# A change to a kernel

A Trainium2 kernel in raw Bass. Each change is traced through the code before it is run; then its result is given, and at the end why.

## The inputs

The reference program's inputs, by name, type and shape:

~~~text
L0_attn_x: float32 [2, 1024, 256]
L0_attn_weight_qkv: float32 [3072, 256]
L0_attn_weight_proj: float32 [256, 2048]
L0_ffn_SU_ug: float32 [256]
L0_ffn_SU_dp: float32 [1024]
L0_ffn_Wscale_ug: float32 [2048]
L0_ffn_Wscale_dp: float32 [256]
L0_ffn_W_up: float32 [1024, 256]
L0_ffn_W_gate: float32 [1024, 256]
L0_ffn_W_down: float32 [256, 1024]
L0_c: float32 [2, 256]
L0_wmod: float32 [256, 1536]
~~~

## The kernel

This version passes the check below. Parts that the changes do not touch are left out, as marked.

~~~python
import numpy as np
import concourse.bass as bass
from concourse import mybir
from contextlib import ExitStack
F32 = mybir.dt.float32
F32R = mybir.dt.float32r
ALU = mybir.AluOpType
ACT = mybir.ActivationFunctionType
AX = mybir.AxisListType
P = 128
B, SEQ, HID = 2, 1024, 256
NKV, QPG, D = 4, 4, 128
INTER = 1024
KH = HID // P
NT = SEQ // P
NM = INTER // P
CH = 512
CT = CH // P
NC_B = SEQ // CH
LP = 2
NP = NT // LP
GW = (QPG + 2) * D
SCALE = float(D) ** -0.5
EPS = 1e-5
MASKED = -1e30
# ... lines 26 to 32 stand in the diff
UNITS, MOVED = [], []
for (big, small), order in zip(WINDOWS, ORDER):
    for n, kind in enumerate(order):
        UNITS.append((small, order[:n].count("s")) if kind == "s" else (big, n - order[:n].count("s")))
        if kind == "x":
            MOVED.append(len(UNITS) - 1)
NU = len(UNITS)
LAST = {i: max(n for n, u in enumerate(UNITS) if u[0] == i) for i in range(NT)}
SCORED = [i for pair in WINDOWS for i in pair]
FINISHED = [i for big, small in WINDOWS for i in (small, big)]
SA, CA, GA, SB, CB, GB = range(6)
QS = [[("q", h, half) for h in range(QPG)] for half in range(2)]
# ... lines 45 to 48 left out
def moved(t, n):
    return n in MOVED and (t + 1 < TURNS or UNITS[n][0] > 5)
def group_units(i):
    return [j for row, j in (UNITS[n] for n in MOVED) if row == i]
def chunks(t):
    return CHUNKS_LATER if t else CHUNKS_FIRST
def window(i):
    return min(i, NT - 1 - i)
CHUNKS_AT = (3, 3, 3, 3)
def walk():
    def scores(t, i):
        return [(t, "S", i, h) for h in range(QPG)]
    s7 = scores(0, NT - 1)
    out = [(0, "C", 0, 0), (0, "C", 1, 0), (0, "L0", 0, 0), (0, "C", 2, 0), (0, "LH0", 0, 0), (0, "C", 3, 0), (0, "M", 0, 0)]
    out += [(0, "C", c, 0) for c in (4, 5, 6)] + [(0, "G", 0, 0), (0, "C", 7, 0), (0, "WM", 0, 0), (0, "WP", 0, 0)]
    for h in range(QPG):
        out += [(0, "C", 8 + h, 0), s7[h]]
    for t in range(TURNS):
        s0, s6 = scores(t, 0), scores(t, NT - 2)
        rest = [(t - 1, "Y", i, 0) for i in WINDOWS[-1][::-1]] if t else []
        turns7 = [(t, "X", NT - 1, h) for h in range(QPG)]
# ... lines 70 to 72 left out
        def value():
            n = behind.pop(0)
            out.append((t, "V", n, 0))
            if due and due[0][0] == 1:
                out.append((t, "Y", due.pop(0)[1], 0))
            for row in due:
                row[0] -= 1
            if n == LAST[UNITS[n][0]]:
                due.append([3 if n >= NU - 3 else 2, UNITS[n][0]])
        for p, pair in enumerate(WINDOWS):
            units = [n for n, u in enumerate(UNITS) if u[0] in pair]
            fill, squares = [[] for _ in units], [[] for _ in units]
            if t + 1 < TURNS and 0 < p + 1 < NW or t + 1 == TURNS and p == 0:
                for h, k in enumerate((3, 4, 5, 7) if p == 0 < t else (4, 5, 6, 8) if p == 0 else (3, 4, 5, 6)):
                    squares[k].append((t, "X", WINDOWS[p + 1][0], h))
            elif t + 1 < TURNS:
                squares[7].append((t + 1, "X", NT - 1, 0))
                squares[8].append((t + 1, "X", NT - 1, 1))
            if t == p == 0:
                squares[0] += turns7[:2]
                squares[1] += turns7[2:]
            if p + 1 < NW:
                for k, item in enumerate([item for i in WINDOWS[p + 1] for item in scores(t, i)][p == 0 and t > 0:]):
                    fill[k + (p == 0) * (1 if not t else (k > 1) + (k > 2))].append(item)
            elif t + 1 < TURNS:
                left = [(t + 1, "C", c, 0) for c in range(NC)]
                for k, many in enumerate(CHUNKS_AT):
                    fill[k] += left[:many]
                    del left[:many]
# ... lines 102 to 112 stand in the diff
            if t + 1 == TURNS and p == 3:
                fill[0].append((t, "B", 0, 0))
                fill[4].append((t, "B", 1, 0))
            if t + 1 == TURNS and p == 3:
                fill[5].append((t, "H", 0, 0))
            for n, extra, square in zip(units, fill, squares):
                if n + 1 < NU and moved(t, n + 1):
                    out.append((t, "E", n + 1, 0))
                out += extra[:1] + ([] if moved(t, n) else [(t, "T", n, 0)]) + extra[1:]
                behind.append(n)
# ... lines 123 to 125 left out
        while behind:
            if len(behind) == LAG and t + 1 < TURNS:
# ... lines 128 to 130 left out
        assert [i for _, i in due] == list(WINDOWS[-1][::-1])
    return out + [(TURNS - 1, "Y", i, 0) for i in WINDOWS[-1][::-1]]
WALK = walk()
TRANSPOSED = [(t, n) for t, what, n, _ in WALK if what == "T"]
ENTERED = [(t, n) for t, what, n, _ in WALK if what == "E"]
SQUARED = [(t, i, h) for t, what, i, h in WALK if what == "X"]
GROUPS = list(dict.fromkeys((t, i) for t, i, _ in SQUARED))
assert GROUPS == list(dict.fromkeys((t, UNITS[n][0]) for t, n in ENTERED))
TURNED = [(t, what, k) for t, what, n, _ in WALK for k in {"T": (n,), "VT": (0, 1), "L": (0,)}.get(what, ())]
PIECES = [0, 1, 4, 5, 2, 3]
FIRST = [("P", 0), ("P", 1), ("G", 0), ("P", 2), ("G", 1), ("D", 0), ("P", 3), ("G", 2), ("D", 1), ("P", 4), ("G", 3),
         ("D", 2), ("P", 5), ("G", 4), ("D", 3), ("L", 0), ("G", 5), ("D", 4), ("L", 1), ("G", 6), ("D", 5), ("L", 2),
         ("G", 7), ("L", 3), ("D", 6)]
# ... lines 144 to 146 left out
def build(nc, x_in, wqkv, wproj, wmod, c_cols, wug, wdn, su_ug, su_dp, ws_ug, ws_dp, ident_in, mask_in, had_in, out, spill):
    ctx = ExitStack()
    with ctx:
        def sb(name, shape, dt=F32):
            return ctx.enter_context(nc.sbuf_tensor(name, shape, dt))
        def sem(name):
            return ctx.enter_context(nc.semaphore(name))
        x = sb("x", [P, B * NT, HID])
        h_hi = sb("h_hi", [P, KH, B * SEQ], F32R)
        h_lo = sb("h_lo", [P, KH, B * SEQ], F32R)
        q_hi = sb("q_hi", [P, QPG, SEQ], F32R)
        q_lo = sb("q_lo", [P, QPG, SEQ], F32R)
        k_hi = sb("k_hi", [P, SEQ], F32R)
        k_lo = sb("k_lo", [P, SEQ], F32R)
        v_hi = sb("v_hi", [P, NT, D], F32R)
        v_lo = sb("v_lo", [P, NT, D], F32R)
        prob = sb("prob", [P, 2, QPG, SEQ + P])
        pt_hi = sb("pt_hi", [P, 4, CH], F32R)
        pt_lo = sb("pt_lo", [P, 4, CH], F32R)
        o_hi = sb("o_hi", [P, 2, CH], F32R)
        o_lo = sb("o_lo", [P, 2, CH], F32R)
        w_raw = sb("w_raw", [P, KH, GW])
        w_hi = sb("w_hi", [P, KH, GW], F32R)
        w_lo = sb("w_lo", [P, KH, GW], F32R)
# ... lines 171 to 173 left out
        raw_down = sb("raw_down", [P, NM * HID])
        blocks = sb("blocks", [P, GROUP * CH])
# ... lines 176 to 181 left out
        ident = sb("ident", [P, P])
# ... lines 183 to 199 left out
        def part(start, *shape):
            size = int(np.prod(shape))
            names = "abcd"[:len(shape)]
            return flat[:, start:start + size].rearrange(
# ... lines 204 to 206 left out
        xhat = [xhat0, part(0, LP, HID)]
        h32 = [h320, part(512, KH, LP * P)]
        wmod_sb = part(1024, KH, 6 * HID)
        scb = part(1024 + KH * 6 * HID, KH, B, P)
# ... lines 211 to 213 left out
        raw += [raw_down[:, n * KH * CH:(n + 1) * KH * CH].rearrange("p (k n) -> p k n", k=KH) for n in range(2)]
        raw_dn = raw_down[:, :].rearrange("p (a k o n) -> p a k o n", a=2, k=KH, o=2)
# ... lines 216 to 218 left out
        raw_hi = [w_hi[:, :, 0:CH], o_hi[:, :, :]]
        raw_lo = [w_lo[:, :, 0:CH], o_lo[:, :, :]]
# ... lines 221 to 224 left out
        g_hi, g_lo = pt_hi, pt_lo
        psum = [ctx.enter_context(nc.psum_tensor(f"ps{n}", [P, 2 * CH], F32)) for n in range(4)]
        S = [psum[0], psum[1]]
        T = [psum[2][:, 0:CH], psum[2][:, CH:2 * CH]]
        X = [psum[3][:, 0:CH], psum[3][:, CH:2 * CH]]
        O = [X[(window(i) + (i < CT)) % 2] for i in range(NT)]
        x_in_s = [sem(f"x_loaded{c}") for c in range(NC_B)] + [sem("x_loaded_rest")]
        x_first_s = [sem(f"x_first_loaded{g}") for g in range(2)]
        c_s, ident_s, small_s = sem("c_loaded"), sem("ident_loaded"), sem("small_loaded")
        wmod_s = [sem(f"wmod_loaded{n}") for n in range(2)]
        wraw_s = sem("w_raw_loaded")
        wpraw_s = sem("wp_raw_loaded")
        consts, mods_read = sem("constants_made"), sem("modulations_read")
        silu_e = sem("mod_exp")
        silu_c = sem("mod_silu")
        mod_mm = sem("mod_multiplied")
        mod_ok, gate_ok = sem("mod_ready"), sem("gate_ready")
        dve_self = sem("dve_self")
        pool_self = sem("pool_self")
        w_hi_s, wp_scaled, wp_hi_s = sem("w_hi_done"), sem("wp_scaled"), sem("wp_hi_done")
        w_first_s, w_key_s = sem("w_first_hi_done"), sem("w_key_ready")
        dve_gate, act_gate, pool_gate = sem("dve_gate"), sem("act_gate"), sem("pool_gate")
        ln = [{k: sem(f"ln{r}_{k}") for k in ("stats", "aggr", "vare", "rstd", "xhat", "tr", "h32", "hi", "lo")} for r in range(3)]
        LN_SLOTS = [2, 1, 1]
        qkv_done, qkv_hi, qkv_lo = sem("qkv_done"), sem("qkv_hi"), sem("qkv_lo")
        vt_done, vtr_done, v_hi_s, v_lo_s = sem("vt_done"), sem("vtr_done"), sem("v_hi_done"), sem("v_lo_done")
# ... lines 251 to 258 stand in the diff
        raw_s = [sem(f"raw_loaded{n}") for n in range(5)]
        had_s, fly_s = sem("had_loaded"), sem("butterflies")
        rhi_s, rlo_s, fmm_s, fhi_s, wf_ok = (sem("raw_hi_done"), sem("raw_lo_done"), sem("hadamard_done"),
                                             sem("wf_hi"), sem("wf_ready"))
        rlo0_s, rhi1_s = sem("raw_lo_first_done"), sem("raw_hi_second_done")
        gu_s, silu_s, g32_s, ghi_s, g_ok = sem("gate_up_done"), sem("silu_done"), sem("g32_done"), sem("g_hi_done"), sem("g_ready")
        dn_s, scaled_s, fin_s, out_s = sem("down_done"), sem("down_scaled"), sem("out_ready"), [sem(f"out_stored{a}") for a in range(KH)]
        PER_PE = {qkv_done: 12, vtr_done: 2, s_done: 32, pv_done: NU, y_done: NT}
        PER_ACT = {qkv_hi: 10, vt_done: 2, v_hi_s: 2, exp_done: 32, oh_done: NT}
        PER_DVE = {qkv_lo: 10, v_lo_s: 2, max_done: 32, ol_done: NT, add_done: NT}
        PER_POOL = {prob_done: 32, rinv_done: 32}
        per = {s.name: n for d in (PER_PE, PER_ACT, PER_DVE, PER_POOL) for s, n in d.items()}
        def this(s, t, k):
            return (t + 1) * per[s.name] + k
        def bank(t, c):
            if t == 0 and c >= 8:
                return X[c % 2]
            return S[c % 4 // 2][:, c % 2 * CH:(c % 2 + 1) * CH]
        def nth(t, c):
            return len([x for x in chunks(t)[:c] if (x[0] == "v") == (chunks(t)[c][0] == "v")]) + 1
        def transposed(t, n):
            return TRANSPOSED.index((t, n)) + 1
        def entered(t, n):
# ... lines 282 to 300 stand in the diff
            m = TURNED.index((t, what, n)) - 2
            if m < 0:
                return ln[0]["lo"], NP + LN_SLOTS[0]
            t, what, n = TURNED[m]
            if what == "T":
                return ptl_done, transposed(t, n)
            if what == "VT":
                return v_lo_s, this(v_lo_s, t, n + 1)
            return ln[1]["h32"], t + 2
        def evicted(t, c):
            s = vt_done if chunks(t)[c][0] == "v" else qkv_lo
            return s, this(s, t, nth(t, c))
        def scored(i, h):
            return SCORED.index(i) * QPG + h + 1
        def place(i):
            return window(i) % 2 * 2 + (i < CT)
        def row(i, h, start=0, stop=None):
            at = (NT - i) * P if i < CT else 0
            return prob[:, window(i) % 2, h, at + start:at + ((i + 1) * P if stop is None else stop)]
        def out_slot(i):
            return FINISHED.index(i) % 2
        def score_banks(i, h):
            at = 0 if halves(i)[0] == 2 else h // 2 * CH
            return S[h % 2][:, at:at + halves(i)[0] * CH]
        def ln_step(r, b, g, slot):
            if r == 1:
                return b * NKV + g, b * -NT + g * LP + NT, b * -1 + 1, b
            n = g * LN_SLOTS[r] + slot
            return n, r // 2 * NT + n * LP, r // 2, r // 2
        W = [X if n == 1 else T for n in range(len(PIECES))]
        def g_slot(m):
            return 2 if m == NM - 1 else m % 2
        def ln_bank(r, b, g, slot):
            if r == 1:
                return ring(b * NKV + g, "L")
            return T[g % 2] if r == 2 else T[slot]
        block = ctx.enter_context(nc.Block())
        @block.sync
        def _(sp):
            for a in range(KH):
                sp.sem_inc(out_s[a], 16)
            def load_x(c):
                sp.dma_start(x[:, c * CT:(c + 1) * CT, :],
                             x_in[c * CT:(c + 1) * CT, :, :].rearrange("t p n -> p t n")).then_inc(x_in_s[min(c, NC_B)], 16)
            def load_wmod(n):
                part_n = slice((0, 2, 6)[n] * HID, (0, 2, 6)[n + 1] * HID)
                sp.dma_start(wmod_sb[:, :, part_n], wmod[:, part_n].rearrange("(k p) n -> p k n", p=P)).then_inc(wmod_s[n], 16)
            sp.dma_start(sc[:, 0, :, :], c_cols).then_inc(c_s, 16)
            for g in range(2):
                sp.dma_start(x[:, g * LP:(g + 1) * LP, :],
                             x_in[g * LP:(g + 1) * LP, :, :].rearrange("t p n -> p t n")).then_inc(x_first_s[g], 16)
                if g == 0:
                    load_wmod(0)
            sp.dma_start(w_raw[:, :, :], wqkv[0, :, :].rearrange("p (k n) -> p k n", k=KH)).then_inc(wraw_s, 16)
            load_x(1)
            load_wmod(1)
            sp.dma_start(mask_f[:, :], mask_in).then_inc(small_s, 16)
            def load_wp(t):
                sp.wait_ge(wp_ready, t + 1)
# ... lines 360 to 391 stand in the diff
            for n in range(4):
                done = [m for m, (i, j) in enumerate(UNITS) if window(i) % 2 == n // 2]
                sp.wait_ge(t_done, transposed(TURNS - 1, done[-1]))
                sp.dma_start(raw[n], wug[n, :, :].rearrange("p (k n) -> p k n", k=KH)).then_inc(raw_s[n], 16)
            with sp.Fori(0, B * NC_B) as c:
                for a in range(KH):
                    sp.wait_ge(fin_s, c * KH + a + 1)
                    sp.dma_start(out[bass.ds(c * CT + 2 * a, 2), :, :].rearrange("t p n -> p t n"),
                                 o_out[:, 2 * a:2 * a + 2, :]).then_inc(out_s[a], 16)
            for a in range(KH):
                sp.wait_ge(out_s[a], 16 * (B * NC_B + 1))
        @block.gpsimd
        def _(pool):
            g_ = nc.gpsimd
# ... lines 406 to 408 left out
            g_.memset(mone[:, :], -1.0)
            g_.memset(mhalf[:, :], -0.5).then_inc(pool_self, 1)
            def ln_rstd(r, b, g, slot):
                n = ln_step(r, b, g, slot)[0]
                pool.wait_ge(ln[r]["vare"], n + 1)
                g_.tensor_tensor(rstd[:, slot, :], vare[:, slot, :], mhalf[:, :], ALU.pow).then_inc(ln[r]["rstd"], 1)
            def ln_low(r, b, g, slot):
                n, block, _, _ = ln_step(r, b, g, slot)
                pool.wait_ge(ln[r]["hi"], n + LN_SLOTS[r] + 1)
                at = bass.ds(block * P, LP * P)
                g_.tensor_tensor(h_lo[:, :, at], h32[slot][:, :, :], h_hi[:, :, at].bitcast(F32), ALU.subtract).then_inc(ln[r]["lo"], 1)
            def split_w():
                g_.tensor_scalar(w_hi[:, :, :], w_raw[:, :, :], 1.0, 1.0, ALU.mult, ALU.mult).then_inc(w_hi_s, 1)
# ... lines 422 to 429 left out
            def butterfly(stage):
                w = raw_dn
                if stage == 0:
                    pool.wait_ge(raw_s[4], 16)
                    g_.tensor_tensor(sum_dn, w[:, :, :, 0, :], w[:, :, :, 1, :], ALU.add)
                    g_.tensor_tensor(dif_dn, w[:, :, :, 0, :], w[:, :, :, 1, :], ALU.subtract).then_inc(fly_s, 1)
                else:
                    pool.wait_ge(fly_s, 1)
                    for one, z in enumerate((sum_dn, dif_dn)):
                        g_.tensor_tensor(w[:, 0, :, one, :], z[:, 0, :, :], z[:, 1, :, :], ALU.add)
                        last = g_.tensor_tensor(w[:, 1, :, one, :], z[:, 0, :, :], z[:, 1, :, :], ALU.subtract)
                    last.then_inc(fly_s, 1)
            def scale_wp(t):
                pool.wait_ge(gate_ok, 1)
                pool.wait_ge(wpraw_s, (t + 1) * 16)
                g_.tensor_tensor(wp_raw[:, :, :], wp_raw[:, :, :],
                                 ga_row[:, t // NKV:t // NKV + 1, :].to_broadcast([P, QPG, HID]), ALU.mult).then_inc(wp_scaled, 1)
            def split_wp(t):
                pool.wait_ge(y_done, this(y_done, t, 0))
                pool.wait_ge(wp_scaled, t + 1)
                pool.sem_inc(pool_gate, 1)
                g_.tensor_scalar(wp_hi[:, :, :], wp_raw[:, :, :], 1.0, 1.0, ALU.mult, ALU.mult).then_inc(wp_hi_s, 1)
                pool.wait_ge(wp_hi_s, t + 1)
                g_.tensor_tensor(wp_lo[:, :, :], wp_raw[:, :, :], wp_hi[:, :, :].bitcast(F32), ALU.subtract).then_inc(wp_ready, 1)
            def normalise(t, i, h):
                e = scored(i, h)
                at = place(i)
                pool.wait_ge(exp_done, this(exp_done, t, e))
                g_.tensor_tensor(rinv[:, at, h:h + 1], rsum[:, at, h:h + 1], mone[:, :], ALU.pow).then_inc(rinv_done, 1)
                pool.wait_ge(rinv_done, this(rinv_done, t, e))
                pool.sem_inc(pool_gate, 1)
                g_.tensor_scalar(row(i, h), row(i, h), rinv[:, at, h:h + 1], 1.0, ALU.mult, ALU.mult).then_inc(prob_done, 1)
            for t, what, n, h in WALK:
                if what == "LF":
# ... lines 464 to 478 stand in the diff
                    scale_wp(t)
                if what == "WP":
                    split_wp(t)
            def raw_high(n):
                if n >= 2:
                    pool.wait_ge(fmm_s, (n - 1) * KH)
                g_.tensor_scalar(raw_hi[n % 2], raw[PIECES[n]], 1.0, 1.0, ALU.mult, ALU.mult).then_inc(rhi_s, 1)
            pool.wait_ge(raw_s[0], 16)
            raw_high(0)
            pool.wait_ge(rhi_s, 1)
            g_.tensor_tensor(raw_lo[0], raw[0], raw_hi[0].bitcast(F32), ALU.subtract).then_inc(rlo0_s, 1)
# ... lines 490 to 500 left out
        def _(act):
            a_ = nc.scalar
# ... lines 503 to 507 left out
            act.dma_start(ident[:, :], ident_in).then_inc(ident_s, 16)
            act.wait_ge(c_s, 16)
            a_.activation(sc[:, 1, :, :], sc[:, 0, :, :], ACT.Exp, scale=-1.0).then_inc(silu_e, 1)
# ... lines 511 to 514 left out
            def ln_modulate(r, b, g, slot):
# ... lines 516 to 518 left out
                act.wait_ge(ln[r]["tr"], n + LN_SLOTS[r] + 1)
                for k in range(KH):
                    last = a_.activation(h32[slot][:, k, :], ln_bank(r, b, g, slot)[:, k * LP * P:(k + 1) * LP * P], ACT.Identity,
# ... lines 522 to 524 left out
            act.wait_ge(wraw_s, 16)
            a_.activation(w_hi[:, :, :], w_raw[:, :, :], ACT.Copy).then_inc(w_first_s, 1)
# ... lines 527 to 529 left out
            def v_high(t):
                for n in range(2):
                    act.wait_ge(vtr_done, this(vtr_done, t, n + 1))
                    a_.activation(v_hi[:, 4 * n:4 * n + 4, :].rearrange("p j d -> p (j d)"), ring(t, "VT", n), ACT.Copy).then_inc(v_hi_s, 1)
            def chunk(t, c):
                what, h, half = chunks(t)[c]
                act.wait_ge(qkv_done, this(qkv_done, t, c + 1))
                span = slice(half * CH, (half + 1) * CH)
                if what == "v":
                    a_.activation(vt[:, span], bank(t, c), ACT.Copy).then_inc(vt_done, 1)
                elif what == "k":
                    a_.activation(k_hi[:, span], bank(t, c), ACT.Copy).then_inc(qkv_hi, 1)
                else:
                    a_.activation(q_hi[:, h, span], bank(t, c), ACT.Copy, scale=SCALE).then_inc(qkv_hi, 1)
            waiting = []
            def exps():
                while waiting:
                    t, i, h = waiting.pop(0)
                    nb, w = halves(i)
                    act.wait_ge(max_done, this(max_done, t, scored(i, h)))
                    a_.activation(row(i, h).rearrange("p (a n) -> p a n", a=nb),
# ... lines 551 to 553 left out
            for t, what, n, h in WALK:
# ... lines 555 to 565 left out
                if what == "L":
                    exps()
                    ln_modulate(1, t // NKV, t % NKV, 0)
                if what == "S":
                    exps()
                    waiting.append((t, n, h))
                if what == "T":
                    act.wait_ge(t_done, transposed(t, n))
                    a_.activation(pt_hi[:, n % 4, :], ring(t, "T", n), ACT.Copy).then_inc(pth_done, 1)
                    exps()
                if what == "E":
                    act.wait_ge(pv_done, this(pv_done, t, n - 3))
                    act.wait_ge(*landed(t, UNITS[n][0]))
                    a_.activation(by_head(pt_hi, n), swapped_tile(n), ACT.Copy).then_inc(eh_done, 1)
                    exps()
                if what == "V" and moved(t, n + LAG):
                    exps()
                if what == "V" and n == LAST[UNITS[n][0]]:
                    i = UNITS[n][0]
                    act.wait_ge(pv_done, this(pv_done, t, n + 1))
                    a_.activation(o_hi[:, out_slot(i), :], O[i], ACT.Copy).then_inc(oh_done, 1)
            act.wait_ge(small_s, 5 * 16)
            a_.activation(sc[:, 1, :, :], sc[:, 0, :, :], ACT.Silu)
            act.wait_ge(raw_s[1], 16)
            act.wait_ge(y_done, (TURNS + 1) * NT)
            a_.activation(raw_hi[1], raw[1], ACT.Copy).then_inc(rhi1_s, 1)
            def weights_high(n):
                piece = PIECES[n]
                for k in range(KH):
                    act.wait_ge(fmm_s, n * KH + k + 1)
                    if piece < 4:
                        a_.activation(wu_hi[:, k, piece * CH:(piece + 1) * CH], W[n][k], ACT.Identity,
                                      scale=su_u[:, k:k + 1]).then_inc(fhi_s, 1)
                    else:
                        for one in range(2):
                            m = 2 * (piece - 4) + one
                            last = a_.activation(wd_hi[k][:, m, :], W[n][k][:, one * HID:(one + 1) * HID],
                                                 ACT.Identity, scale=su_d[:, 4 * k + m:4 * k + m + 1])
                        last.then_inc(fhi_s, 1)
            def gate(c, m):
                act.wait_ge(g32_s, c * NM + m + 1)
                act.wait_ge(gu_s, c * NM + m + 1)
                a_.activation(silu[:, m % 2, :], S[m % 2][:, 0:CH], ACT.Silu,
                              scale=ws_u[:, NM + m:NM + m + 1]).then_inc(silu_s, 1)
            for what, n in FIRST:
# ... lines 611 to 614 left out
                if what == "L":
# ... lines 616 to 620 left out
        def _(dve):
# ... lines 622 to 655 left out
            def ln_normalise(r, b, g, slot):
                s = ln[r]
                n, block, _, _ = ln_step(r, b, g, slot)
                dve.wait_ge(s["tr"], n + 1)
# ... lines 660 to 668 left out
            def ln_low(r, b, g, slot):
                n, block, _, _ = ln_step(r, b, g, slot)
                dve.wait_ge(ln[r]["hi"], n + LN_SLOTS[r] + 1)
                at = slice(block * P, (block + LP) * P)
                v_.tensor_tensor(h_lo[:, :, at], h32[slot][:, :, :], h_hi[:, :, at].bitcast(F32), ALU.subtract).then_inc(ln[r]["lo"], 1)
# ... lines 674 to 682 left out
            for slot in range(2):
                ln_high(0, 0, 0, slot)
                ln_low(0, 0, 0, slot)
                if slot == 0:
                    at = slice(QPG * D, (QPG + 1) * D)
                    v_.tensor_tensor(w_lo[:, :, at], w_raw[:, :, at], w_hi[:, :, at].bitcast(F32), ALU.subtract).then_inc(w_key_s, 1)
            for at in (slice(0, QPG * D), slice((QPG + 1) * D, GW)):
                last = v_.tensor_tensor(w_lo[:, :, at], w_raw[:, :, at], w_hi[:, :, at].bitcast(F32), ALU.subtract)
            last.then_inc(w_ready, 1)
# ... lines 692 to 696 left out
            def modulations():
# ... lines 698 to 700 left out
                v_.tensor_copy(cols[:, SB:CB + 1, :, :],
                               T[1][:, SB * KH * B:(CB + 1) * KH * B].rearrange("p (v k b) -> p v k b", v=2, k=KH)).then_inc(mods_read, 1)
# ... lines 703 to 707 left out
            def gate_down(k):
# ... lines 709 to 716 left out
                if k == 4:
                    link(v_.tensor_tensor(gb_row[:, :, :], gb_row[:, :, :], ws_row[:, :].unsqueeze(1).to_broadcast([P, B, HID]),
                                          ALU.mult))
            def chunk(t, c):
                what, h, half = chunks(t)[c]
                span = slice(half * CH, (half + 1) * CH)
                dve.wait_ge(qkv_hi, this(qkv_hi, t, nth(t, c)))
                if what == "k":
                    v_.tensor_tensor(k_lo[:, span], bank(t, c), k_hi[:, span].bitcast(F32), ALU.subtract).then_inc(qkv_lo, 1)
                else:
                    v_.scalar_tensor_tensor(q_lo[:, h, span], bank(t, c), SCALE, q_hi[:, h, span].bitcast(F32),
                                            ALU.mult, ALU.subtract).then_inc(qkv_lo, 1)
            def v_low(t):
                for n in range(2):
                    dve.wait_ge(v_hi_s, this(v_hi_s, t, n + 1))
                    v_.tensor_tensor(v_lo[:, 4 * n:4 * n + 4, :].rearrange("p j d -> p (j d)"), ring(t, "VT", n),
                                     v_hi[:, 4 * n:4 * n + 4, :].rearrange("p j d -> p (j d)").bitcast(F32),
                                     ALU.subtract).then_inc(v_lo_s, 1)
            for t, what, n, h in WALK:
# ... lines 736 to 738 left out
                    modulations()
                if what == "LH0":
                    for slot in range(2):
                        ln_high(0, 0, 1, slot)
                        ln_low(0, 0, 1, slot)
                if what == "H":
                    dve.wait_ge(had_s, 16)
                    for a in range(2):
                        last = v_.tensor_copy(had_r[a], had_f[:, a, :])
# ... lines 748 to 767 stand in the diff
                    v_low(t)
                if what == "LF":
                    dve.wait_ge(x_in_s[2], (B - 1) * NC_B * 16)
                    dve.wait_ge(add_done, this(add_done, t, 0))
                    ln_front(1, t // NKV, t % NKV, 0)
                if what == "LN":
                    ln_normalise(1, t // NKV, t % NKV, 0)
                if what == "LH":
                    ln_high(1, t // NKV, t % NKV, 0)
                if what == "S":
                    nb, w = halves(n)
                    dve.wait_ge(s_done, this(s_done, t, scored(n, h)))
                    scores = score_banks(n, h).rearrange("p (a n) -> p a n", a=nb)[:, :, 0:w]
                    late = mask_f[:, SEQ - nb * w:SEQ].rearrange("p (a n) -> p a n", a=nb)
                    v_.tensor_tensor_reduce(scores, scores, late, -1.0, 3.0e38, ALU.add, ALU.min,
                                            nmax[:, place(n), h:h + 1]).then_inc(max_done, 1)
                if what == "T":
                    dve.wait_ge(pth_done, transposed(t, n))
                    v_.tensor_tensor(pt_lo[:, n % 4, :], ring(t, "T", n), pt_hi[:, n % 4, :].bitcast(F32),
                                     ALU.subtract).then_inc(ptl_done, 1)
                if what == "V" and n == LAST[UNITS[n][0]]:
                    i = UNITS[n][0]
                    dve.wait_ge(oh_done, this(oh_done, t, FINISHED.index(i) + 1))
                    v_.tensor_tensor(o_lo[:, out_slot(i), :], O[i], o_hi[:, out_slot(i), :].bitcast(F32),
                                     ALU.subtract).then_inc(ol_done, 1)
                if what == "Y":
                    dve.wait_ge(y_done, this(y_done, t, FINISHED.index(n) + 1))
                    tile = x[:, t // NKV * NT + n, :]
                    v_.tensor_tensor(tile, O[n][:, 0:HID], tile, ALU.add).then_inc(add_done, 1)
            def raw_low(n):
                if n == 1:
                    dve.wait_ge(rhi1_s, 1)
                else:
                    dve.wait_ge(rhi_s, n)
                v_.tensor_tensor(raw_lo[n % 2], raw[PIECES[n]], raw_hi[n % 2].bitcast(F32), ALU.subtract).then_inc(rlo_s, 1)
            def weights_low(n):
                piece = PIECES[n]
                for k in range(KH):
                    dve.wait_ge(fhi_s, n * KH + k + 1)
                    if piece < 4:
                        at = slice(piece * CH, (piece + 1) * CH)
                        v_.scalar_tensor_tensor(wu_lo[:, k, at], W[n][k], su_u[:, k:k + 1], wu_hi[:, k, at].bitcast(F32),
                                                ALU.mult, ALU.subtract).then_inc(wf_ok, 1)
                    else:
                        for one in range(2):
                            m = 2 * (piece - 4) + one
                            last = v_.scalar_tensor_tensor(wd_lo[k][:, m, :], W[n][k][:, one * HID:(one + 1) * HID],
                                                           su_d[:, 4 * k + m:4 * k + m + 1], wd_hi[k][:, m, :].bitcast(F32),
                                                           ALU.mult, ALU.subtract)
                        last.then_inc(wf_ok, 1)
            raw_low(1)
            def gated(c, m):
# ... lines 820 to 825 left out
                v_.tensor_tensor(g_lo[:, g_slot(m), :], g32[:, m % 2, :], g_hi[:, g_slot(m), :].bitcast(F32),
                                 ALU.subtract).then_inc(g_ok, 1)
            def scale_out(c):
                for a in range(KH):
                    dve.wait_ge(dn_s, c * KH + a + 1)
                    v_.tensor_tensor(scaled[:, 2 * a:2 * a + 2, :], X[a].rearrange("p (j n) -> p j n", j=2),
                                     gb_row[:, bass.ds(c // NC_B, 1), :].to_broadcast([P, 2, HID]), ALU.mult).then_inc(scaled_s, 1)
# ... lines 833 to 865 left out
        def _(pe):
            mm, tr = nc.tensor.matmul, nc.tensor.transpose
            for s, n in PER_PE.items():
                pe.sem_inc(s, n)
            def three(dst, w_h, w_l, r_h, r_l, start, stop):
                mm(dst, w_h, r_h, start=start, stop=False)
                mm(dst, w_h, r_l, start=False, stop=False)
                return mm(dst, w_l, r_h, start=False, stop=stop)
            for r, slots in enumerate(LN_SLOTS):
                pe.sem_inc(ln[r]["tr"], slots)
# ... lines 876 to 881 left out
            def ln_transpose(r, b, g, slot):
# ... lines 883 to 892 left out
                last.then_inc(ln[r]["tr"], 1)
# ... lines 894 to 912 left out
            def chunk(t, c):
                what, h, half = chunks(t)[c]
                if t == c == 0:
                    pe.wait_ge(w_key_s, 1)
                if c == (0 if t else 1):
                    pe.wait_ge(w_ready, t + 1)
                if c == 0:
                    pe.wait_ge(exp_done, this(exp_done, t, 0))
# ... lines 921 to 927 left out
                at = {"q": h, "k": QPG, "v": QPG + 1}[what] * D
                start = t // NKV * SEQ + half * CH
                for k in range(KH):
                    last = three(bank(t, c), w_hi[:, k, at:at + D], w_lo[:, k, at:at + D],
                                 h_hi[:, k, start:start + CH], h_lo[:, k, start:start + CH], k == 0, k == KH - 1)
                last.then_inc(qkv_done, 1)
            def v_transpose(t):
                for n in range(2):
                    pe.wait_ge(*ring_free(t, "VT", n))
                    pe.wait_ge(vt_done, this(vt_done, t, n + 1))
                    for j in range(4):
                        last = tr(ring(t, "VT", n)[:, j * P:(j + 1) * P], vt[:, (4 * n + j) * P:(4 * n + j + 1) * P], ident[:, :])
                    last.then_inc(vtr_done, 1)
            for t, what, n, h in WALK:
# ... lines 942 to 950 left out
                if what == "L":
                    pe.wait_ge(*ring_free(t, "L"))
                    ln_transpose(1, t // NKV, t % NKV, 0)
                if what == "S":
# ... lines 955 to 958 left out
                    elif e <= QPG and not t:
                        pe.wait_ge(*evicted(t, e + 5))
                    if e > 2:
                        pe.wait_ge(exp_done, this(exp_done, t, e - 2 if n >= CT or h < 2 else e - 4))
                    nb, w = halves(n)
                    wide = max(w, 2 * P)
                    q_at = slice(n * P, (n + 1) * P)
# ... lines 966 to 971 left out
                           start=False, stop=False)
                    for a in range(nb):
                        last = mm(dst[:, a * CH:a * CH + wide], q_lo[:, h, q_at], k_hi[:, a * w:a * w + wide],
                                  start=False, stop=True)
                    last.then_inc(s_done, 1)
                if what == "T":
                    i, j = UNITS[n]
                    pe.wait_ge(*ring_free(t, "T", n))
# ... lines 980 to 986 stand in the diff
                    p = window(i)
                    if j == 0 and t == p == 0:
                        pe.wait_ge(*evicted(t, NC - 2 if i >= CT else NC - 1))
                    elif j == 0 and i >= CT:
                        pe.wait_ge(add_done, this(add_done, t, 2 * p - 1))
                    elif j == 0:
                        pe.wait_ge(add_done, this(add_done, t, 2 * p))
# ... lines 994 to 1000 stand in the diff
                          j == 0, j == i).then_inc(pv_done, 1)
                if what == "Y":
                    f = FINISHED.index(n) + 1
                    if f == 1:
# ... lines 1005 to 1012 stand in the diff
                if n == 0:
                    pe.wait_ge(ptl_done, len(TRANSPOSED))
                    pe.wait_ge(consts, 1)
                    pe.wait_ge(rlo0_s, 1)
                else:
                    if n > 1:
                        pe.wait_ge(wf_ok, KH * n)
                    pe.wait_ge(rlo_s, n)
# ... lines 1021 to 1028 left out
            def gate_up(c, m):
                pe.wait_ge(g32_s, c * NM + m + 1)
                at = m // 2 * CH + m % 2 * P
                for a in (0, 1):
                    for k in range(KH):
                        col = at + (0 if a else 2 * P)
                        last = three(S[m % 2][:, a * CH:(a + 1) * CH], wu_hi[:, k, col:col + P], wu_lo[:, k, col:col + P],
# ... lines 1036 to 1038 left out
            def down(c, m):
# ... lines 1040 to 1042 left out
                for tile in range(CT):
                    at = slice(tile * P, (tile + 1) * P)
                    last = three(X[tile // 2][:, tile % 2 * HID:(tile % 2 + 1) * HID],
                                 g_hi[:, g_slot(m), at], g_lo[:, g_slot(m), at],
# ... lines 1047 to 1049 left out
            for what, n in FIRST:
                if what == "P":
                    weights(n)
                if what == "G":
                    if n == 0:
                        pe.wait_ge(ln[1]["lo"], TURNS + LN_SLOTS[1])
                    if n % 2 == 0:
                        pe.wait_ge(wf_ok, KH * (PIECES.index(n // 2) + 1))
                    gate_up(0, n)
                if what == "D":
                    if n in (0, 2):
                        pe.wait_ge(wf_ok, KH * (PIECES.index(4 + n // 2) + 1))
# ... lines 1062 to 1077 left out
def kernel(**inputs):
# ... lines 1079 to 1106 left out
    for name, a in arrays.items():
        a = np.ascontiguousarray(a)
        feed[f"in_{name}"] = a
        args.append(nc.dram_tensor(f"in_{name}", a.shape, mybir.dt.from_np(a.dtype), kind="ExternalInput").ap())
    args.append(nc.dram_tensor("out_y", (B * NT, P, HID), F32, kind="ExternalOutput").ap())
    args.append(nc.dram_tensor("spill", (2, P, GROUP * CH), F32, kind="Internal").ap())
# ... lines 1113 to 1115 left out
~~~

## The check

Each version is built for the chip and then run in the instruction-level simulator with its race detector on. The run must end, and the outputs must be finite and agree with the reference within bounds. A version can fail by a data race, a semaphore race, a deadlock, NaN or inf, wrong values, a read of memory that it has not written, or a refusal by the build. The simulator fills memory that was never written with NaN and refuses most reads of bytes that still belong to an earlier tile.

## Change 1, to the kernel above

~~~diff
--- before.py
+++ after.py
@@ -26,7 +26,7 @@
 TURNS = B * NKV
 NW = NT // 2
 WINDOWS = [(NT - 1 - p, p) for p in range(NW)]
-ORDER = ("bbbsbbxxx", "bbbsxsxxx", "bbbssxsxx", "bbbssxssx")
+ORDER = ("bbbsbbxxx", "bbbssxxxx", "bbbssxsxx", "bbbssxssx")
 QB = 32
 NB = P // QB
 GROUP = 4
@@ -102,11 +102,15 @@
                 for h, item in enumerate(scores(t + 1, NT - 1) + scores(t + 1, 0)[:1]):
                     fill[len(CHUNKS_AT) + h].append(item)
                 fill[1].append((t + 1, "WM", 0, 0))
-            if p == 1:
-                for k, what in ((0, "LF"), (3, "LN"), (5, "L"), (6, "LH"), (7, "LL")):
+            if p == 2:
+                for k, what in ((0, "LF"), (2, "LN"), (3, "L"), (4, "LH"), (5, "LL")):
                     fill[k].append((t, what, 0, 0))
-            if p == 2 and t + 1 < TURNS:
+            if p == 1 and t == 0:
                 fill[3].append((t, "W", 0, 0))
+            if p == 3 and t + 2 < TURNS:
+                fill[4].append((t + 1, "WH", 0, 0))
+                for k in range(3):
+                    squares[5 + k].append((t + 1, "WL", k, 0))
             if p == 3 and t == 1:
                 for k in range(5):
                     fill[k + 3].append((t, "GB", k, 0))
@@ -251,8 +255,10 @@
         s_done, max_done, exp_done = sem("scores_done"), sem("max_done"), sem("exp_done")
         rinv_done, prob_done = sem("rinv_done"), sem("prob_done")
         t_done, pth_done, ptl_done = sem("transposed"), sem("pt_hi_done"), sem("pt_lo_done")
-        block_done, spill_s, swap_s = sem("blocks_turned"), [sem(f"blocks_spilled{n}") for n in range(2)], [sem(f"blocks_swapped{n}") for n in range(2)]
-        eh_done, el_done = sem("swapped_hi_done"), sem("swapped_lo_done")
+        block_done = sem("blocks_turned")
+        spill_s = [[sem(f"blocks_spilled{n}{half}") for half in range(2)] for n in range(2)]
+        swap_s = [sem(f"blocks_swapped{n}") for n in range(2)]
+        eh_done, el_dve, el_pool = sem("swapped_hi_done"), sem("swapped_lo_by_vector"), sem("swapped_lo_by_pool")
         pv_done, oh_done, ol_done = sem("pv_done"), sem("o_hi_done"), sem("o_lo_done")
         y_done, add_done = sem("y_done"), sem("x_added")
         w_ready, wp_ready = sem("w_ready"), sem("wp_ready")
@@ -282,19 +288,29 @@
             return ENTERED.index((t, n)) + 1
         def squared(t, i, h):
             return SQUARED.index((t, i, h)) + 1
-        def spilled(t, i):
+        def spilled(t, i, half):
             g = GROUPS.index((t, i))
-            return spill_s[g % 2], (g // 2 + 1) * 16
+            return spill_s[g % 2][half], (g // 2 + 1) * 16
         def landed(t, i):
             g = GROUPS.index((t, i))
-            return swap_s[g % 2], (g // 2 + 1) * 16 * NB
+            return swap_s[g % 2], (g // 2 + 1) * 16 * NB * 2
+        def on_pool(n):
+            return MOVED.index(n) % 2 == 0
+        def low_done(t, n):
+            mine = [(u, m) for u, m in ENTERED if on_pool(m) == on_pool(n)]
+            return el_pool if on_pool(n) else el_dve, mine.index((t, n)) + 1
+        def half_of(tile, i, half):
+            size = len(group_units(i)) * 2 * P
+            return tile[:, half * size:(half + 1) * size]
         def swapped_tile(n):
             i, j = UNITS[n]
             mine = group_units(i)
-            tile = raw_down[:, 0:len(mine) * CH].rearrange("p (a j h q) -> p a j h q", a=NB, j=len(mine), h=QPG)
-            return tile[:, :, mine.index(j), :, :].rearrange("p a h q -> p h a q")
+            tile = raw_down[:, 0:len(mine) * CH].rearrange("p (z a j n) -> p z a j n", z=2, a=NB, j=len(mine))
+            return tile[:, :, :, mine.index(j), :]
         def by_head(pt, n):
-            return pt[:, n % 4, :].rearrange("p (h a q) -> p h a q", h=QPG, a=NB)
+            return pt[:, n % 4, :].rearrange("p (z a n) -> p z a n", z=2, a=NB)
+        def of_head(columns, h):
+            return columns.rearrange("p (z a h q) -> p z h a q", z=2, a=NB, h=2)[:, h // 2, h % 2, :, :]
         def ring(t, what, n=0):
             return T[TURNED.index((t, what, n)) % 2]
         def ring_free(t, what, n=0):
@@ -360,32 +376,40 @@
                 sp.dma_start(wp_raw[:, :, :],
                              wproj[t % NKV, :, :].rearrange("p (h n) -> p h n", h=QPG)).then_inc(wpraw_s, 16)
             def swap_blocks(t, i):
-                g, size = GROUPS.index((t, i)), len(group_units(i))
-                sp.wait_ge(block_done, squared(t, i, QPG - 1))
-                sp.dma_start(spill[g % 2, :, 0:size * CH], blocks[:, 0:size * CH]).then_inc(spill_s[g % 2], 16)
-                sp.wait_ge(*spilled(t, i))
+                g, size = GROUPS.index((t, i)), len(group_units(i)) * QB * 2
+                for half in range(2):
+                    sp.wait_ge(block_done, squared(t, i, 2 * half + 1))
+                    sp.dma_start(half_of(spill[g % 2, :, :], i, half),
+                                 half_of(blocks[:, :], i, half)).then_inc(spill_s[g % 2][half], 16)
                 if g:
                     t_of, i_of = GROUPS[g - 1]
-                    sp.wait_ge(el_done, max(entered(t_of, n) for n in MOVED if UNITS[n][0] == i_of))
-                for kb in range(NB):
-                    sp.dma_start(raw_down[kb * QB:(kb + 1) * QB, 0:size * CH].rearrange("p (a n) -> p a n", a=NB),
-                                 spill[g % 2, :, kb * size * P:(kb + 1) * size * P].rearrange(
-                                     "(a p) n -> p a n", a=NB)).then_inc(swap_s[g % 2], 16)
+                    for n in [n for n in MOVED if UNITS[n][0] == i_of][-2:]:
+                        sp.wait_ge(*low_done(t_of, n))
+                for half in range(2):
+                    sp.wait_ge(*spilled(t, i, half))
+                    for kb in range(NB):
+                        sp.dma_start(half_of(raw_down[kb * QB:(kb + 1) * QB, :], i, half).rearrange("p (a n) -> p a n", a=NB),
+                                     half_of(spill[g % 2, :, :], i, half)[:, kb * size:(kb + 1) * size].rearrange(
+                                         "(a p) n -> p a n", a=NB)).then_inc(swap_s[g % 2], 16)
+            def load_w(t):
+                sp.dma_start(w_raw[:, :, :], wqkv[t % NKV, :, :].rearrange("p (k n) -> p k n", k=KH)).then_inc(wraw_s, 16)
             load_wp(0)
             load_x(2)
             load_x(3)
+            sp.wait_ge(w_ready, 1)
+            load_w(1)
             for t in range(TURNS):
                 swap_blocks(t, NT - 1)
-                if t + 1 < TURNS:
-                    sp.wait_ge(w_ready, t + 1)
-                    sp.dma_start(w_raw[:, :, :],
-                                 wqkv[(t + 1) % NKV, :, :].rearrange("p (k n) -> p k n", k=KH)).then_inc(wraw_s, 16)
-                    load_wp(t + 1)
                 swap_blocks(t, NT - 2)
+                if t + 2 < TURNS:
+                    sp.wait_ge(w_ready, t + 2)
+                    load_w(t + 2)
                 if t + 1 < TURNS:
                     swap_blocks(t, NT - 3)
+                    load_wp(t + 1)
                     swap_blocks(t, NT - 4)
-            sp.wait_ge(el_done, len(ENTERED))
+            for n in [n for n in MOVED if UNITS[n][0] == NT - 2][-2:]:
+                sp.wait_ge(*low_done(TURNS - 1, n))
             sp.dma_start(raw_down[:, :], wdn).then_inc(raw_s[4], 16)
             sp.wait_ge(t_done, transposed(TURNS - 1, LAST[WINDOWS[2][0]]))
             sp.dma_start(had_f, had_in.rearrange("p (a n) -> p a n", a=2)).then_inc(had_s, 16)
@@ -464,15 +488,24 @@
                     ln_rstd(1, t // NKV, t % NKV, 0)
                 if what == "S":
                     normalise(t, n, h)
+                if what == "E":
+                    if on_pool(n):
+                        pool.wait_ge(eh_done, entered(t, n))
+                        g_.tensor_tensor(by_head(pt_lo, n), swapped_tile(n), by_head(pt_hi, n).bitcast(F32),
+                                         ALU.subtract).then_inc(el_pool, 1)
                 if what == "LL":
                     ln_low(1, t // NKV, t % NKV, 0)
                 if what == "W":
                     pool.wait_ge(wraw_s, (t + 2) * 16)
                     pool.wait_ge(qkv_done, this(qkv_done, t, 12))
                     split_w()
-                    pool.wait_ge(w_hi_s, t + 1)
+                    pool.wait_ge(w_hi_s, 1)
                     g_.tensor_tensor(w_lo[:, :, :], w_raw[:, :, :], w_hi[:, :, :].bitcast(F32),
                                      ALU.subtract).then_inc(w_ready, 1)
+                if what == "WH":
+                    pool.wait_ge(wraw_s, (t + 2) * 16)
+                    pool.wait_ge(qkv_done, this(qkv_done, t, 12))
+                    split_w()
                 if what == "B":
                     butterfly(n)
                 if what == "WM":
@@ -748,20 +781,28 @@
                     last.then_inc(consts, 1)
                 if what == "G":
                     gates()
+                if what == "WL":
+                    dve.wait_ge(w_hi_s, t + 1)
+                    at = slice(n * 2 * D, (n + 1) * 2 * D)
+                    last = v_.tensor_tensor(w_lo[:, :, at], w_raw[:, :, at], w_hi[:, :, at].bitcast(F32), ALU.subtract)
+                    if n == 2:
+                        last.then_inc(w_ready, 1)
                 if what == "GB":
                     if n == 0:
-                        dve.wait_ge(*spilled(t, WINDOWS[-1][0]))
+                        for half in range(2):
+                            dve.wait_ge(*spilled(t, WINDOWS[-1][0], half))
                     gate_down(n)
-                if what == "E":
+                if what == "E" and not on_pool(n):
                     dve.wait_ge(eh_done, entered(t, n))
                     v_.tensor_tensor(by_head(pt_lo, n), swapped_tile(n), by_head(pt_hi, n).bitcast(F32),
-                                     ALU.subtract).then_inc(el_done, 1)
+                                     ALU.subtract).then_inc(el_dve, 1)
                 if what == "X":
                     g, mine = GROUPS.index((t, n)), group_units(n)
-                    if h == 0 and g:
-                        dve.wait_ge(*spilled(*GROUPS[g - 1]))
+                    if h % 2 == 0 and g:
+                        for half in (0, 1) if len(group_units(GROUPS[g - 1][1])) != len(mine) else (h // 2,):
+                            dve.wait_ge(*spilled(*GROUPS[g - 1], half))
                     dve.wait_ge(prob_done, this(prob_done, t, scored(n, h)))
-                    v_.transpose(blocks[:, 0:len(mine) * CH].rearrange("p (k j h q) -> p j k h q", k=NB, j=len(mine), h=QPG)[:, :, :, h, :],
+                    v_.transpose(half_of(blocks[:, :], n, h // 2).rearrange("p (k j h q) -> p j k h q", k=NB, j=len(mine), h=2)[:, :, :, h % 2, :],
                                  row(n, h, mine[0] * P, (n + 1) * P).rearrange("p (j k q) -> p j k q", j=len(mine), k=NB)
                                  ).then_inc(block_done, 1)
                 if what == "VT":
@@ -980,7 +1021,7 @@
                     for q in range(QPG):
                         if j == 0:
                             pe.wait_ge(prob_done, this(prob_done, t, scored(i, q)))
-                        last = tr(ring(t, "T", n)[:, q * P:(q + 1) * P], row(i, q, j * P, (j + 1) * P), ident[:, :])
+                        last = tr(of_head(ring(t, "T", n), q), row(i, q, j * P, (j + 1) * P), ident[:, :])
                     last.then_inc(t_done, 1)
                 if what == "V":
                     i, j = UNITS[n]
@@ -994,7 +1035,7 @@
                     if n == 0:
                         pe.wait_ge(v_lo_s, this(v_lo_s, t, 2))
                     if moved(t, n):
-                        pe.wait_ge(el_done, entered(t, n))
+                        pe.wait_ge(*low_done(t, n))
                     else:
                         pe.wait_ge(ptl_done, transposed(t, n))
                     three(O[i], v_hi[:, j, :], v_lo[:, j, :], pt_hi[:, n % 4, :], pt_lo[:, n % 4, :],
@@ -1005,8 +1046,7 @@
                         pe.wait_ge(wp_ready, t + 2)
                     pe.wait_ge(ol_done, this(ol_done, t, f))
                     for q in range(QPG):
-                        at = slice(q * P, (q + 1) * P)
-                        last = three(O[n][:, 0:HID], o_hi[:, out_slot(n), at], o_lo[:, out_slot(n), at],
+                        last = three(O[n][:, 0:HID], of_head(o_hi[:, out_slot(n), :], q), of_head(o_lo[:, out_slot(n), :], q),
                                      wp_hi[:, q, :], wp_lo[:, q, :], q == 0, q == QPG - 1)
                     last.then_inc(y_done, 1)
             def weights(n):
~~~

### Trace

1. The hunks, in order.
- ORDER[1] becomes "bbbssxxxx".
- walk(): LF/LN/L/LH/LL move from window 1 to window 2. "W" happens only at t=0, p=1. "WH" and "WL" are new in window 3.
- Semaphores: spill_s becomes 2x2; el_done splits into el_dve and el_pool.
- Helpers: spilled, landed, low_done, half_of, swapped_tile, by_head and of_head.
- SP: spill and swap by halves, load_w early, load_wp later.
- Pool: E for even members of MOVED, and WH.
- DVE: WL, E for odd members, X writing halves of `blocks`.
- PE: transposes into `of_head`, V waits on low_done, Y reads o_hi/o_lo by `of_head`.

2. Units. Window 0 is units 0..8 with x at 6,7,8. Window 1 is 9..17 with x at 14..17. Window 2 has 23,25,26 and window 3 has 32,35. Row 6 has bbb plus xxxx, j=0..6, and row 1 has units 12,13. Group sizes are 3,4,3,2 and the largest, 4*512=2048, equals GROUP*CH. Pool owns 6,8,15,17,25,32; DVE owns 7,14,16,23,26,35.

3. Layout. X writes half z as (k j h q) with h=2, q=32, so each k has len*64 columns. SP's `size = len*QB*2` is the same len*64, and half_of gives len*256 = 4*len*64. The swap places block kb on partitions 32kb.. and query block a in the columns, giving (z a j n) with n=64, which is what swapped_tile reads. For len=3 a half is 768 columns and kb=3 reads 576..767. The tile then has shape [P,2,4,64], equal to by_head's. Column = z*256+a*64+h*32+q, head = 2z+h, query = 32a+q.

4. Do untransferred tiles have the same layout? `tr(of_head(ring(...), q), ...)` puts head q at z=q//2, h=q%2, as [P,4,32] with a step of 64. The four heads cover all 512 columns. The PV sum keeps the column order, and Y picks `of_head(o_hi...)` for the stationary operand, so row m is query m. Every reader of O in this layout is ACT's o_hi copy or DVE's o_lo subtraction, both elementwise over the bank. Values agree.

5. Legality. The transpose output is fp32, so the Trainium skill's pairing rule for 1- and 2-byte transposes (PSUM page) does not apply; it lies in one bank, and nothing accumulates there. The stationary view has 128 columns on 128 partitions, dim 0 stepping one row. Pool's E operands are in SBUF only: raw_down, pt_hi, pt_lo. They have three free dims, as many as the old by_head had. Whether the builder's shape check takes [P,4,32] against a [P,128] input cannot be seen; element counts agree.

6. `blocks` reuse. X at h=0 of group g waits spilled(g-1), for both halves when sizes differ. The sequence 3,4,3,2,3 never repeats a neighbour, so always both. Half 1 of g-1 is spilled after block_done for h=3, earlier in DVE order, and SP issues it before its low_done wait. No cycle.

7. DRAM `spill` reuse. Spill of g+2 overwrites spill[g%2], read by the swaps of g. SP reaches it after swap_blocks(g+1), which waits low_done for group g. Each low step follows eh_done, and ACT waited landed(g). Each group adds 2*NB DMAs of 16, so 128, matching `16 * NB * 2`. The semaphore's next user, g+2, is issued after landed(g), so the counts cannot mix.

8. raw_down reuse: do the last two members cover both engines? Row 7: 7 (DVE), 8 (Pool). Row 6: 16 (DVE), 17 (Pool). Row 5: 25 (Pool), 26 (DVE). Row 4: 32 (Pool), 35 (DVE). Each engine appears once, as its last. Could Pool's 17 complete on one core while 15 runs on another? An instruction's completion needs all eight cores, and each core takes its queue in order, so 15's shares precede 17's. The final load of wdn waits for row 6 of turn 7 the same way; row 6 is the last group there.

9. pt slots. ACT E(n) waits pv_done n-3, so V(n-4), the slot's old reader, has finished. Pool's pt_lo write waits eh_done entered(t,n), so it is behind that. PE waits `low_done(t, n)`; its index counts ENTERED filtered by engine, the order in which each engine walks. pt_hi is covered through eh_done.

10. Weights. w_ready: 1 at start, 2 from W at t=0, then one per WL label 1..6, reaching 8. PE needs t+1, at most 8 for turn 7. WL waits w_hi_s label+1: W makes 1, WH label 1 makes 2. WH label L waits wraw_s (L+2)*16; loads are wqkv 0, 1, then load_w(t+2) after w_ready t+2, so load L+2 is the weights of turn L+1. Is w_hi still read? WH waits qkv_done of turn L count 12, and WL inherits it for w_lo. The three WL slices cover 0..767, all of GW, and DVE's strict FIFO puts slices 0 and 1 before the increment on slice 2. w_raw is not reloaded until that increment.

11. Cycle around WH? fill[4] holds S(t+1,7,0) first, then WH. Chunks of t+1 end at fill[3]. ACT flushes the exp at T of unit 31, so Pool's normalise finishes and WH runs; DVE's WL at squares[5] follows. X(t+1,7,0) at squares[7] needs prob_done that preceded WH. Closed.

12. SP order at t=0: load_w(1) waits w_ready 1, which the initial DVE split gives without SP. After row 6, load_w(2) waits w_ready 2; Pool's W at window 1 needs wraw_s 32, already issued. For t≥1 that count came from the previous window 3. load_wp(t+1) is after row 5's swap, which needs low of 16 and 17, in window 1; Pool needs it at WM in window 3. It does not wait on anything later.

13. Four consecutive moved units. E14..E17 sit at units 13..16 and wait for V10..V13. V12 needs add_done 2; Y of row 7 is emitted after V10, before. PE's scores there need exps two or four back. ACT's `moved(t, n + LAG)` flush serves units without T. Row 1 now ends at unit 13: Y(1) follows V15, before V18 waits add 3, and Y(6) follows V19, before V21 waits add 4. Output slot 0 is next written at unit 24, long after Y(1).

14. LN move. Relative order LF, LN, L, LH, LL is kept, on indices 0,2,3,4,5. LL at t=3 is in window 2, before the turn 4 chunks in window 3. LF's add_done wait is for earlier turns. The ring is derived from TURNED, and L comes after its unit's T on all engines. The alias of had_f is left out, so its relation to the LN buffers cannot be shown; its wait on the last transpose of row 5 is unchanged.

15. GB waits both halves of spilled(1, row 4), whose X is in window 2; SP reaches it after load_wp(2), whose wp_ready 3 is not behind GB. Closed.

16. No fault stands. The riskiest new access is Pool's read of raw_down and write of pt_lo. It is closed by `pool.wait_ge(eh_done, entered(t, n))` ahead of it, and by SP's `sp.wait_ge(*low_done(t_of, n))` and PE's low_done wait behind it. What remains is the builder's view of the [P,4,32] outputs and the left-out aliases. The forecast is that the version passes.

Verdict before the run: it passes the check (chance of passing: 83 in 100).

### Result

The version was refused by the build.

~~~text
AssertionError: matmul: the stationary operand (lhsT) lowers to [[1024, 128], [64, 4], [1, 32]], which must be a [K, M] pattern with exactly one free dimension (got 3 dims including the partition dim); slice or rearrange lhsT so its free dims merge (the compiler back end: "RHS AP can only have one free dimension")
  line 1153, in kernel: build(nc, *args)
  line 906, in build: @block.tensor
  line 1049, in _: last = three(O[n][:, 0:HID], of_head(o_hi[:, out_slot(n), :], q), of_head(o_lo[:, out_slot(n), :], q),
  line 912, in three: mm(dst, w_h, r_h, start=start, stop=False)
~~~

## Trying a fix

The message concerns the stationary operand of `mm(dst, w_h, r_h, ...)` in `three`, called from Y. `of_head(o_hi[:, out_slot(n), :], q)` fixes z and h and leaves a and q. The row of `o_hi` is 2 * CH = 1024, which gives [1024, 128]; a steps h * q = 64 over NB = 4 and q steps 1 over QB = 32. A step of 64 cannot merge with a run of 32, but `lhsT` needs one free dimension. The change's new Y line set this off, for `o_lo` too. Each head must lie in one free dimension before Y. The O evacuation can reorder once per row, half by half with three free dimensions, which leaves the swaps untouched. The transpose's `of_head` is an output, and the V operands are whole contiguous tiles, so neither needs mending.

~~~diff
--- before.py
+++ after.py
@@ -312,4 +312,8 @@
         def of_head(columns, h):
             return columns.rearrange("p (z a h q) -> p z h a q", z=2, a=NB, h=2)[:, h // 2, h % 2, :, :]
+        def summed_half(i, z):
+            return O[i][:, z * 2 * P:(z + 1) * 2 * P].rearrange("p (a h q) -> p h a q", a=NB, h=2)
+        def headed_half(o, i, z):
+            return o[:, out_slot(i), z * 2 * P:(z + 1) * 2 * P].rearrange("p (h a q) -> p h a q", h=2, a=NB)
         def ring(t, what, n=0):
             return T[TURNED.index((t, what, n)) % 2]
@@ -617,5 +621,7 @@
                     i = UNITS[n][0]
                     act.wait_ge(pv_done, this(pv_done, t, n + 1))
-                    a_.activation(o_hi[:, out_slot(i), :], O[i], ACT.Copy).then_inc(oh_done, 1)
+                    for z in range(2):
+                        last = a_.activation(headed_half(o_hi, i, z), summed_half(i, z), ACT.Copy)
+                    last.then_inc(oh_done, 1)
             act.wait_ge(small_s, 5 * 16)
             a_.activation(sc[:, 1, :, :], sc[:, 0, :, :], ACT.Silu)
@@ -830,6 +836,8 @@
                     i = UNITS[n][0]
                     dve.wait_ge(oh_done, this(oh_done, t, FINISHED.index(i) + 1))
-                    v_.tensor_tensor(o_lo[:, out_slot(i), :], O[i], o_hi[:, out_slot(i), :].bitcast(F32),
-                                     ALU.subtract).then_inc(ol_done, 1)
+                    for z in range(2):
+                        last = v_.tensor_tensor(headed_half(o_lo, i, z), summed_half(i, z), headed_half(o_hi, i, z).bitcast(F32),
+                                                ALU.subtract)
+                    last.then_inc(ol_done, 1)
                 if what == "Y":
                     dve.wait_ge(y_done, this(y_done, t, FINISHED.index(n) + 1))
@@ -1047,5 +1055,6 @@
                     pe.wait_ge(ol_done, this(ol_done, t, f))
                     for q in range(QPG):
-                        last = three(O[n][:, 0:HID], of_head(o_hi[:, out_slot(n), :], q), of_head(o_lo[:, out_slot(n), :], q),
+                        at = slice(q * P, (q + 1) * P)
+                        last = three(O[n][:, 0:HID], o_hi[:, out_slot(n), at], o_lo[:, out_slot(n), at],
                                      wp_hi[:, q, :], wp_lo[:, q, :], q == 0, q == QPG - 1)
                     last.then_inc(y_done, 1)
~~~

Head 2z+h now fills columns (2z+h)*128 onward with queries 32a+q in order, so each Y slice is one run of 128. The two half instructions keep one increment on the second, so `oh_done` and `ol_done` counts stay. Three free dimensions match what `by_head` already used. The refusal came in the last printed engine block, so earlier blocks were accepted; a race or deadlock in the new weights and swap schedule could still show. Chance of passing: 82 in 100.

The patched version passed the check.

The run confirms the repair: the refusal is gone, and the regrouped halves of `o_hi` and `o_lo` give outputs within bounds. It also clears the race or deadlock feared in the forecast, in the simulator; the patched version was not run on a chip. This cures the fault. Only Y's reads by `of_head` are given up, and each row's eviction now takes two instructions on each of the two engines. No other place needs mending.

## Why change 1 failed

The rule that decides the case comes from the message: outside `perf_mode=DoubleRow`, a matmul's stationary operand is one partition dim and exactly one free dim, so a view of several free dims has to merge into one. Before the change `o_hi[:, out_slot(n), at]` kept to it, because each head was a contiguous slice of 128 columns. The evictions copied `O[i]` column for column, and `O[i]` was in head order too.

On a chip. The build refuses this version, so no program exists and nothing reaches a chip.

The trace in hindsight. Step 5 went wrong. It visited the operand and wrote "The stationary view has 128 columns on 128 partitions, dim 0 stepping one row." It counted elements and checked the partition dim, but never wrote out the free dims. Step 4 is right on the order of the values, but it took "Y picks `of_head(o_hi...)` for the stationary operand" as settled once the query order came out right. Step 3 already had the formula z*256+a*64+h*32+q, from which the free dims could be read.

Step 5's open doubt was placed on the transpose output `of_head(ring(t, "T", n), q)`. The tensor block emits T items before the first Y, and the assertion came only at Y, so that output had been accepted; the patched version keeps it unchanged and passes. Step 16 repeated that doubt and named a Pool access as the riskiest, which left the stationary operand out of the ranking. The deciding counts in steps 2 and 10 hold.

To carry over. When a change reorders columns that later feed a matmul's stationary operand, write that operand as [step, count] pairs and check that its free dims merge into one; an equal element count and a correct order do not show it.
